# A change to a kernel

A Trainium2 kernel in raw Bass. Each change is traced through the code before it is run; then its result is given, and at the end why.

## The inputs

The reference program's inputs, by name, type and shape:

~~~text
x: float32 [1250, 768]
src: int32 [41250]
dst: int32 [41250]
L0_gnn_W: float32 [768, 768]
L0_gnn_b: float32 [768]
L1_gnn_W1: float32 [768, 1024]
L1_gnn_a_src1: float32 [4, 256]
L1_gnn_a_dst1: float32 [4, 256]
L1_gnn_b1: float32 [1024]
L1_gnn_g1: float32 [1024]
L1_gnn_be1: float32 [1024]
L1_gnn_Wr1: float32 [768, 1024]
L1_gnn_br1: float32 [1024]
L1_gnn_W2: float32 [1024, 768]
L1_gnn_a_src2: float32 [1, 768]
L1_gnn_a_dst2: float32 [1, 768]
L1_gnn_b2: float32 [768]
L1_gnn_g2: float32 [768]
L1_gnn_be2: float32 [768]
L1_gnn_Wr2: float32 [1024, 768]
L1_gnn_br2: float32 [768]
~~~

## The kernel

This version passes the check below. Parts that the changes do not touch are left out, as marked.

~~~python
from contextlib import ExitStack
import concourse.bass as bass
from concourse import mybir
P = 128
N = 1250
T = -(-N // P)
NP = T * P
LAST = N - (T - 1) * P
E = 41250
ET = -(-E // P)
D = 768
KD = D // P
H, HID = 4, 256
HC = H * HID
KH = HC // P
HS = HID + 2
XS = D + 2
WSCALE = 64.0
LN_EPS = 1e-5
SOFTMAX_EPS = 1e-16
SLOPE = 0.2
NEG_BIG = -3e38
WD = 16
NB = NP // WD
SUBS = P // WD
G = 6
GP = G // 2
KSLOTS, CSLOTS = 4, 3
ETP = -(-ET // G) * G
IOTAS = 8
TAIL = 1
PACK = 10
W_LAG = 2
HELD = 5
FETCH_LAG = 4
HS_FIRST = 3
def pieces_until(b):
    return max(0, min(b + 1 - W_LAG, KD)) if b < SUBS else KD + (b + 1 - SUBS) * ((T - 1) * KD - HELD) // (NB - SUBS)
def done_block(t):
    return next(b for b in range(NB) if pieces_until(b) >= (t + 1) * KD)
FETCH = {done_block(t) + 2: t + 2 for t in range(T - 2)}
G_SHIFT = 18
G_INVERSE = -(-2 ** G_SHIFT // G)
EG = -(-ET // P)
KS = 2 * NP
PAD_DST = 2000
RANGE_BIG = 1024.0
F16_EXACT = 2048
C1 = 5
W1C = C1 * P
PSLOTS = 5
ESLOTS = 6
LEAD = 2
EVICT_AT = 3
NORM_AT = {6: 0, 15: 1}
TR_AT = {8: 0, 17: 1}
H1_AT = {12: 0, 21: 1}
W2_AT = (17, 20, 24, 27, 30, 34, 36, 38)
DOT_AT = {12: 4, 20: 5, 28: 6, 36: 7}
EARLY_DOTS = KH - len(DOT_AT)
EARLY = len(NORM_AT)
LAYER2 = ["tr2", "x0", "tr3", "x1", "x2", "tr4", "x3", "tr5", "x4", "tr6", "r0", "x5", "tr7", "r1", "tr8", "x6", "tr9", "x7", "x8", "x9"]
AHEAD_R = 2
WR1_AT = {5: (0,), 6: (1, 2), 7: (3,), 8: (4, 5)}
C2 = 2
W2C = C1 * P
HALVES = T // C1
E2SLOTS, F2SLOTS = 4, 2
AHEAD = 2
PAIRS = 3
R2_AFTER = {1: 5, 4: 6, 7: 7, 10: 8, 13: 9}
ATT_BANKS = [[(ch * C1 + j) % 8 for j in range(C1)] for ch in range(H)]
ATT_BANKS += [[(4 + ch * C1 + j) % 6 for j in range(C1)] for ch in range(H)]
def bank_reader(ch, j):
    users = [c * C1 + i for c in range(ch) for i in range(C1) if ATT_BANKS[c][i] == ATT_BANKS[ch][j]]
    return users[-1] + 1 if users else 0
def bank_runs(ch):
    starts = [j for j in range(C1) if j == 0 or ATT_BANKS[ch][j] != ATT_BANKS[ch][j - 1] + 1] + [C1]
    return list(zip(starts, starts[1:]))
KB = 1024
def gnn_program(nc, x, src, dst, W0, b0, W1, a_src1, a_dst1, b1, g1, be1, Wr1, br1,
                W2, a_src2, a_dst2, b2, g2, be2, Wr2, br2, out):
    dt = mybir.dt
    f32, f16, bf16, i32, i16, u16 = dt.float32, dt.float16, dt.bfloat16, dt.int32, dt.int16, dt.uint16
    ALU, AX, ACT = mybir.AluOpType, mybir.AxisListType, mybir.ActivationFunctionType
    ds = bass.ds
    bytes_of = {f32: 4, i32: 4, f16: 2, bf16: 2, i16: 2, u16: 2}
    with ExitStack() as ctx:
        def sem(name):
            return ctx.enter_context(nc.semaphore(name))
        ARENA = 207 * KB
        arena = ctx.enter_context(nc.sbuf_tensor("arena", [P, ARENA // 4], f32))
        psum = ctx.enter_context(nc.psum_tensor("psum", [P, 8 * 512], f32))
        def at(byte, shape, dtype, parts=P):
            n = 1
            for s in shape:
                n *= s
            size = n * bytes_of[dtype]
            assert byte % 4 == 0 and byte + size <= ARENA, (byte, shape)
            v = arena[0:parts, byte // 4:byte // 4 + -(-size // 4)]
            if dtype != f32:
                v = v.bitcast(dtype)
            v = v[:, 0:n]
            if len(shape) == 2:
                v = v.rearrange("p (a b) -> p a b", a=shape[0])
            elif len(shape) == 3:
                v = v.rearrange("p (a b c) -> p a b c", a=shape[0], b=shape[1])
            return v
        pos = 0
        def small(shape, dtype, parts=P):
            nonlocal pos
            v = at(pos, shape, dtype, parts)
            n = 1
            for s in shape:
                n *= s
            pos += -(-n * bytes_of[dtype] // 4) * 4
            return v
        ident = small([P], f32)
        SELF = (T - 1) * WD
        ident_w = small([SELF + T * WD], f16)
        ident_h = ident_w[:, SELF:SELF + P]
        assert SELF >= P - WD and T * WD >= P
        ones_h = small([2], f16)
        half = small([T], f32)
# ... lines 125 to 148 left out
        w2a_lo = small([KH, 2], f16)
        ssum = small([C1], f32)
        rsum = small([C1], f32)
        n_groups = small([NB], i32, 1)
        thr = small([2], f32, NB)
# ... lines 154 to 158 left out
        CT = at(20 * KB, [T, NP], u16)
        assert T * NP * 2 == 25 * KB
        assert 4 * ETP <= 16 * 10 * T and pos >= late_pos + 16 * 10 * T
        less_h = at(125 * KB, [P], f16)
        tmm = at(125 * KB + 256, [2, EG], f32)
# ... lines 164 to 168 left out
        packed = at(late_pos + 4 * ETP, [NB], i32, 1)
        assert 4 * ETP + 4 * NB <= 16 * 10 * T + 8 * C1
        RING = G * (T * WD + P) * 2
        ring_key = [at(4 * KB + i * RING, [GP, T * WD, 2], f16) for i in range(KSLOTS)]
        ring_lo = [at(4 * KB + i * RING + G * T * WD * 2, [GP, P, 2], f16) for i in range(KSLOTS)]
        lo_io = at(125 * KB + 512, [P, 2], i16)
        KEY_IO = 4 * T * WD
        key_io = [at((17 * KB + 512 if j < SUBS // 2 else 92 * KB + 512 - SUBS // 2 * KEY_IO) + j * KEY_IO, [T * WD, 2], i16)
                  for j in range(SUBS)]
        assert KSLOTS * RING <= 13 * KB + 512 and SUBS // 2 * KEY_IO <= 2 * KB + 512
        xt_hi = at(95 * KB, [KD, NP], f16)
        xt_lo = at(110 * KB, [KD, NP], f16)
# ... lines 181 to 194 left out
        range_t, range_at, groups, g_tiles, g_latest, odd, first_up = [
            at(30 * KB + KB * i, [2 * NB if i == 0 else NB], i32, 1) for i in range(7)]
        wst0 = [at((70 + 3 * i) * KB, [D], f32) for i in range(KD)]
        c_hi = at(45 * KB, [T, NP], f16)
# ... lines 199 to 212 left out
        xl = [xl_pairs[h // 2][:, h % 2] for h in range(H)]
        a_junk = at(180 * KB, [8, HID], bf16)
        wr1_hi = at(126 * KB, [KD, HC], f16)
        wr1_lo = at(138 * KB, [KD, HC], f16)
# ... lines 217 to 222 left out
        att = [at((b + 4 * j) * KB, [HC], f32) for b in (95, 126) for j in range(C1)]
# ... lines 224 to 263 left out
        def bank(i, n=512, parts=P):
            return psum[0:parts, 512 * i:512 * i + n]
# ... lines 266 to 273 left out
        p_att = psum.rearrange("p (b n) -> p b n", b=8)
# ... lines 275 to 278 left out
        x1_d = nc.dram_tensor("x1_scratch", [T, P, D], f32).ap()
        r1_d = nc.dram_tensor("r1_scratch", [T, P, HC], f32).ap()
        r2_d = nc.dram_tensor("r2_scratch", [T, P, D], f32).ap()
        neg_d = nc.dram_tensor("neg_scratch", [P, T * NP], bf16).ap()
        as_d = nc.dram_tensor("as_scratch", [8 * NP], f32).ap()
        uv_d = nc.dram_tensor("uv_scratch", [8 * NP], f32).ap()
        def everywhere(row):
            return row.rearrange("(a n) -> a n", a=1).to_broadcast([P, row.shape[0]])
        S = {n: sem(n) for n in """
# ... lines 288 to 306 left out
            def steps_done(new=0):
                nonlocal here
                here += new
                return here + before
            def enter_loop(i, steps):
                nonlocal before
                outside = (here, before)
                before = before + i * steps
                return outside
            def leave_loop(outside, rounds, steps):
                nonlocal here, before
                assert here - outside[0] == steps, (here - outside[0], steps)
                here, before = outside[0] + rounds * steps, outside[1]
# ... lines 320 to 324 left out
        W_ROWS = [(W0, KD), (W1, KD), (Wr1, KD), (W2, KH), (Wr2, KH)]
        W_FIRST = [sum(k for _, k in W_ROWS[:i]) for i in range(5)]
        W_STAGE = [wst0, wst1, wstr1, wst2, wstr2]
        W_PARTS = [[[hi[:, k, :] for k in range(kn)], [lo[:, k, :] for k in range(kn)]]
                   for hi, lo, kn in ((w0_hi, w0_lo, KD), (w1_hi, w1_lo, KD), (wr1_hi, wr1_lo, KD))] + [
                       [[w2[k][:, m, 0:D] for k in range(KH)] for m in range(2)], [wr2_hi, wr2_lo]]
        PRODUCTS = [(step[0], int(step[-1])) for step in LAYER2 if step[0] != "t"] + [("r", t) for t in range(AHEAD_R, T)]
# ... lines 332 to 336 left out
        def _(sp):
# ... lines 338 to 344 left out
            def weights(i, ks=None):
                for k in ks if ks is not None else range(W_ROWS[i][1]):
                    q = W_FIRST[i] + k
                    slots = len(W_STAGE[i])
                    before = q - (slots if k >= slots else 6)
                    if before >= 0:
                        sp.wait_ge(S["w_hi"], before + 1)
                        sp.wait_ge(S["w_lo"], before + 1)
                    sp.dma_start(W_STAGE[i][k % slots], W_ROWS[i][0][k * P:(k + 1) * P, :]).then_inc(S[f"w_in{q % 6}"], 16)
# ... lines 354 to 371 left out
            def dot_row(k):
                if k >= EARLY_DOTS:
                    sp.wait_ge(S["w2a_ok"], k - 1)
                sp.dma_start(W2_DOTS[k][0], W2[k * P:(k + 1) * P, :]).then_inc(S[f"w2a_in{k % 2}"], 16)
# ... lines 376 to 383 left out
            def rows(c, h):
                sp.wait_ge(S["uv_free"], c * H + h + 1)
                for part in range(2):
                    sp.dma_start(uv_row[h % 2][part],
                                 everywhere(uv_d[(part * H + h) * NP + c * W1C:(part * H + h) * NP + (c + 1) * W1C])).then_inc(S[f"uvr{h % 2}"], 16)
            for t in range(T):
                if t == T - 2:
# ... lines 391 to 406 left out
            def residual(t):
                if t >= 2:
                    sp.wait_ge(S["h1_ok"], t - 1)
                sp.dma_start(r_ld[t % 2], r1_d[t]).then_inc(S[f"r_in{t % 2}"], 16)
# ... lines 411 to 444 left out
            def r2_store(t):
                sp.wait_ge(S["r2_sb"], t + 1)
                sp.dma_start(r2_d[t], r_early if t < AHEAD_R else r2_st[t % 2]).then_inc(S[f"r2_out{t % 2}"], 16)
            r2_store(0)
            sp.wait_ge(S["r2_out0"], 16)
# ... lines 450 to 478 left out
        def _(pool):
# ... lines 480 to 503 left out
            def param(name, row, slot, n=HC):
                pool.dma_start(par_rows[:, slot, 0:n], everywhere(row)).then_inc(S[name], 16)
# ... lines 506 to 527 left out
            for pair in xl_pairs:
                pool.memset(pair[:, :, :, HID:HID + 2], 1.0).then_inc(S["xl_ones"], 1)
            pool.wait_ge(S["x1_tr"], T)
            pool.wait_ge(S["x1_out"], 16 * T)
# ... lines 532 to 546 left out
            for t in range(T):
# ... lines 548 to 550 left out
                if t == EARLY:
                    pool.wait_ge(S["p_free"], 2 * H * T)
                    pool.wait_ge(S["w_lo"], W_FIRST[4])
                    pool.memset(xl2_hi[:, :, D:D + 2], 1.0).then_inc(S["xl2_ones"], 1)
# ... lines 555 to 558 left out
            def root(n, js):
                pool.wait_ge(S["ln2_var"], n + 1)
                pool.wait_ge(S["ln2_rstd"], n + 1)
                pool.tensor_tensor(rstd2[:, js], veps2[:, js], half[:, js], ALU.pow).then_inc(S["ln2_rstd"], 1)
# ... lines 563 to 569 left out
        def _(pe):
# ... lines 571 to 581 left out
            def transposes(t):
                pe.wait_ge(S[f"x_in{t}"], 16)
                if t >= 2:
                    pe.wait_ge(S["h_read"], t - 1)
                else:
                    pe.wait_ge(S["ident_ok"], 4)
                for k in range(KD):
                    last = pe.transpose(p_out[t % 2][:, k * P:(k + 1) * P], x_sb[:, t, k * P:(k + 1) * P], ident)
                last.then_inc(S["x_tr"], 1)
            def less_high(t):
                pe.wait_ge(S["xt_hi_ok"], t + 1)
                for a, b in ((0, 4), (4, KD)):
                    for k in range(a, b):
                        pe.matmul(p_out[t % 2][:, k * P:(k + 1) * P], x_sb[:, t, k * P:(k + 1) * P], ident,
                                  start=(k == a), stop=False, is_transpose=True)
                    last = pe.matmul(p_out[t % 2][:, a * P:b * P], less_h, xt_hi[:, a:b, t * P:(t + 1) * P], start=False, stop=True)
                last.then_inc(S["x_tr"], 1)
# ... lines 599 to 607 left out
            def product(o, lhs, rhs, t, kn, width, ks=None, begun=False):
                for k in ks or range(kn):
                    for n, part in enumerate(lhs):
                        for m, w in enumerate(rhs[:2 - n]):
                            for a in range(0, width, 512):
                                b = min(a + 512, width)
                                ins = pe.matmul(o[:, a:b], part[:, k, ds(t * P, P)], w[:, k, a:b],
                                                start=(not begun and k == 0 and n == 0 and m == 0), stop=(k == kn - 1 and n == 1))
                return ins
            NODE_PARTS = {"hh": (xt_hi, w0_hi), "lh": (xt_lo, w0_hi), "hl": (xt_hi, w0_lo)}
            BEGUN = {0: ("hh", "lh"), 1: ("hh",)}
            def node_parts(t, k, names, counted=False):
                for name in names:
                    part, w = NODE_PARTS[name]
                    for a, b in ((0, 512), (512, D)):
                        last = pe.matmul(p_out[t % 2][:, a:b], part[:, k, t * P:(t + 1) * P], w[:, k, a:b],
                                         start=(k == 0 and name == "hh"), stop=(k == KD - 1 and name == "hl"))
                        if counted:
                            last.then_inc(S["blk_done"], 1)
                            counted = False
                return last
# ... lines 629 to 633 left out
            def project_nodes(t, k, counted=False):
                if t == 0:
                    pe.wait_ge(S["w_lo"], k + 1)
                if k == 0:
                    pe.wait_ge(S["xt_lo_ok"], t + 1)
                last = node_parts(t, k, [name for name in NODE_PARTS if name not in BEGUN.get(t, ())], counted)
                if k == KD - 1:
                    last.then_inc(S["h_done"], 1)
# ... lines 642 to 661 left out
            def degrees(t):
                for n, made in ((0, "blk_free"), (1, "clo_ok")):
                    pe.wait_ge(S[made], t + 1 if n else (t + 1) * SUBS)
                    for k in range(T):
                        c = c_lo[:, t, k, :] if n else c_hi[:, k, t * P:(t + 1) * P]
                        last = pe.matmul(p_deg[:, n * T + t:n * T + t + 1], c, ones_h[:, 0:1], start=(k == 0), stop=(k == T - 1))
                last.then_inc(S["deg_done"], 1)
# ... lines 669 to 674 left out
            for b in range(NB):
# ... lines 676 to 683 left out
                if b == NB - 1:
                    assert not counted
                if j == SUBS - 1 and 1 <= t <= T - TAIL:
                    degrees(t - 1)
            for t in range(T - TAIL, T):
# ... lines 689 to 697 left out
            with pe.Fori(0, T // 2) as i:
                for par in range(2):
                    t = i * 2 + par
                    pe.wait_ge(S["gcn_read"], t + 1)
                    def aggregate(counts, k, low=False):
                        for n, part in enumerate((hs_hi, hs_lo)):
                            for a, b in ((0, 512), (512, D)):
                                ins = pe.matmul(p_out[par][:, a:b], counts, part[:, k, a:b],
                                                start=(not low and k == 0 and n == 0),
                                                stop=(not low and k == T - 1 and n == 1))
                        return ins
                    for k in range(T - 1):
                        pe.wait_ge(S["hs_lo_ok"], k + 1)
# ... lines 711 to 719 left out
            def slot_read(t, last):
                if last and last[0] == "neg":
                    pe.wait_ge(S["neg_ok"], last[1] + 1)
                elif last:
                    pe.wait_ge(S["x1t_lo_ok"], last[1] + 3)
            used = [None, None]
            for what, t, *k in X1_ORDER:
# ... lines 727 to 733 left out
                elif what == "neg":
# ... lines 735 to 738 left out
                    used[t % 2] = (what, t)
                elif what == "part":
                    if k[0] == 0:
                        if t == 0:
# ... lines 743 to 755 left out
            for t in range(T):
                o = p_x[t % 2]
                if t < 2:
                    pe.wait_ge(S["xl_read"], T + 1 + t)
                else:
                    pe.wait_ge(S["r1_read"], t - 1)
                for a in (0, 512):
# ... lines 763 to 773 left out
            def product2(o, t, rhs, ks=range(KH), width=D):
                for k in ks:
                    for n, part in enumerate((h1t_hi[t], h1t_lo[t])):
                        for m, w in enumerate(rhs[:2 - n]):
                            for a, b in ((0, 512), (512, width)):
                                ins = pe.matmul(o[:, a:b], part[:, k, :], w[k][:, a:b],
                                                start=(k == 0 and n == 0 and m == 0), stop=(k == KH - 1 and n == 1))
                return ins
            def xl2_tile(t):
                pe.wait_ge(S["h1t_lo_ok"], t + 1)
                product2(p_x[X2_SLOT[t]], t, W2_WIDE, range(KH), XS).then_inc(S["xl2_done"], 1)
            def h1_transposes(t):
                pe.wait_ge(S["h1_ok"], t + 1)
                if t:
                    pe.wait_ge(S["h1t_lo_ok"], t)
                for k in range(KH):
                    last = pe.transpose(p_h[:, k * P:(k + 1) * P], att[t][:, k * P:(k + 1) * P], ident)
                last.then_inc(S["h1_tr"], 1)
            def attend1(n):
                ch, k = n // T, n % T
                pe.wait_ge(S["pf_ok"], n + 1)
                for j in range(C1):
                    if k == 0 and bank_reader(ch, j):
                        pe.wait_ge(S["att_read"], bank_reader(ch, j))
                    elif ch == 0 and k == 0 and j in (2, 4):
                        pe.wait_ge(S["r1_read"], T - 2 + j // 2)
                    last = pe.matmul(p_att[:, ATT_BANKS[ch][j], 0:HID + 1], pf[n % PSLOTS][:, j * P:(j + 1) * P],
                                     xl[ch % H][:, k, 0:HID + 1], start=(k == 0), stop=(k == T - 1))
                last.then_inc(S["p_free"], 1)
            for n in range(H * T):
                attend1(n)
            for n in range(H * T):
                attend1(H * T + n)
                if n in TR_AT:
                    h1_transposes(TR_AT[n])
            def rows_of(column, tiles, o):
                for i, t in enumerate(tiles):
                    last = pe.matmul(o[:, i * P:(i + 1) * P], column[:, t:t + 1].to_broadcast([P, P]), ident, start=True, stop=True)
                return last
            def r2_first(t):
                product2(p_x[R2_SLOT[t]], t, W_PARTS[4], range(KH // 2))
            def r2_second(t):
                product2(p_x[R2_SLOT[t]], t, W_PARTS[4], range(KH // 2, KH)).then_inc(S["r2_done"], 1)
            def slot_free(i):
                if i < 2:
                    pe.wait_ge(S["att_read"], 2 * H * C1 - 2 * (1 - i))
                else:
                    what, t = PRODUCTS[i - 2]
                    pe.wait_ge(S["xl2_lo_ok" if what == "x" else "r2_sb"], t + 1)
            pe.wait_ge(S["w_lo"], W_FIRST[4])
            pe.wait_ge(S["w2x_ok"], 4)
            for step in LAYER2:
                t = int(step[-1])
                if step[:-1] == "tr":
                    h1_transposes(t)
                else:
                    slot_free(PRODUCTS.index((step[0], t)))
                    if step[0] == "x":
                        xl2_tile(t)
                    else:
                        pe.wait_ge(S["w_lo"], W_FIRST[4] + KH)
                        r2_first(t)
                        r2_second(t)
            for t in range(AHEAD_R, T):
                slot_free(PRODUCTS.index(("r", t)))
                r2_first(t)
                if t == AHEAD_R:
                    pe.wait_ge(S["as2_ok"], 1)
                    rows_of(asd[:, 0, :], range(8), p_as2[0])
                    rows_of(asd[:, 0, :], range(8, T), p_as2[1]).then_inc(S["as2_rows"], 1)
                elif t in UV2_AT:
                    half = UV2_AT.index(t)
                    pe.wait_ge(S["uv2_ok"], 1)
                    if half:
                        pe.wait_ge(S["uvr2"], 2)
                    for part in range(2):
                        last = rows_of(uv[:, part, :], range(half * C1, (half + 1) * C1), p_row2[part])
                    last.then_inc(S["uv2_rows"], 1)
                r2_second(t)
            pe.wait_ge(S["xl2_ones"], 1)
            pe.wait_ge(S["uvr2"], 2 * HALVES)
            for t in range(T):
# ... lines 856 to 858 left out
                if c >= 2:
                    pe.wait_ge(S["att2_read"], c - 1)
                for part in (((512, D), (0, 512)) if t == T - 1 else (None,)):
                    for k in range(T):
                        n = t // C1 * T + k
                        if t % C1 == 0:
                            pe.wait_ge(S["pl2_ok"], n + 1)
                        for m, (p, xl2, ones) in enumerate(((pp_hi, xl2_hi, 1), (pp_hi, xl2_lo, 0), (pp_lo, xl2_hi, 1))):
                            for a, b in ((part,) if part else ((0, 512), (512, D))):
                                b += ones if b == D else 0
                                last = pe.matmul(p_att2[c % 2][:, j, a:b], p[n][:, t % C1 * P:(t % C1 + 1) * P], xl2[:, k, a:b],
                                                 start=(k == 0 and m == 0), stop=(k == T - 1 and m == 2))
                    last.then_inc(S["att2_done"], 1)
        @block.scalar
        def _(act):
            def cast(out_, in_, signal, scale=1.0):
                act.activation(out_, in_, ACT.Copy, scale=scale).then_inc(signal, 1)
            def weights(i, ks=None):
                for k in ks if ks is not None else range(W_ROWS[i][1]):
                    q = W_FIRST[i] + k
                    act.wait_ge(S[f"w_in{q % 6}"], 16 * (q // 6 + 1))
                    cast(W_PARTS[i][0][k], W_STAGE[i][k % len(W_STAGE[i])], S["w_hi"], WSCALE)
            def xt_high(t):
                act.wait_ge(S["x_tr"], t + 1 if t < 2 else t + 3)
                cast(xt_hi[:, :, t * P:(t + 1) * P], p_out[t % 2].rearrange("p (k n) -> p k n", k=KD), S["xt_hi_ok"])
            def xt_rest(t):
                act.wait_ge(S["x_tr"], t + 3)
                cast(xt_lo[:, :, t * P:(t + 1) * P], p_out[t % 2].rearrange("p (k n) -> p k n", k=KD), S["xt_lo_ok"])
            def node_evict(t):
                act.wait_ge(S["h_done"], t + 1)
                cast(h_sb[:, t, :], p_out[t % 2], S["h_read"], 1 / WSCALE)
            xt_high(0)
            xt_high(1)
# ... lines 892 to 896 left out
            for b in range(NB):
                t, j = b // SUBS, b % SUBS
                act.wait_ge(S["blk_done"], b + 1)
                for m, signal in ((CT, "ct_ok"), (c_hi, "blk_free")):
                    cast(m[:, :, b * WD:(b + 1) * WD], p_c[b % CSLOTS].rearrange("p (k j) -> p k j", k=T), S[signal])
                if b in FETCH:
                    xt_high(FETCH[b])
# ... lines 904 to 907 left out
            for t in range(T):
                if t == HS_FIRST:
                    node_evict(T - 1)
                    act.wait_ge(S["h_read"], T)
                act.activation(hs_hi[:, t, :], h_sb[:, t, :], ACT.Copy, scale=dinv[:, t:t + 1]).then_inc(S["hs_hi_ok"], 1)
            act.wait_ge(S["hs_lo_ok"], T)
            weights(1)
            for what, t, *_ in X1_ORDER:
                if what == "tr":
                    act.wait_ge(S["x1_tr"], t + 1)
                    cast(x1t_hi[:, :, t * P:(t + 1) * P], p_tr[t % 2].rearrange("p (k n) -> p k n", k=KD), S["x1t_hi_ok"])
                elif what == "xl":
                    weights(2, WR1_AT.get(t, ()))
            act.sem_inc(S["uv_free"], 2)
            def r1_evict(t):
                act.wait_ge(S["r1_done"], t + 1)
                if t >= 2:
                    act.wait_ge(S[f"r1_out{t % 2}"], 16 * (t // 2))
                cast(r_st[t % 2], p_x[t % 2], S["r1_read"], 1 / WSCALE)
            act.wait_ge(S["xl_done"], T)
            for t in range(T - 1):
                r1_evict(t)
            def xl2_high(t):
                act.wait_ge(S["xl2_done"], t + 1)
                cast(xl2_hi[:, t, 0:D], p_x[X2_SLOT[t]][:, 0:D], S["xl2_hi_ok"], 1 / WSCALE)
            def h1_high(t):
                act.wait_ge(S["h1_tr"], t + 1)
                cast(h1t_hi[t], p_h.rearrange("p (k n) -> p k n", k=KH), S["h1t_hi_ok"])
            def evict(ch):
                act.wait_ge(S["rsum_ok"], ch + 1)
                for j in range(C1):
                    act.activation(att[ch // H * C1 + j][:, ch % H * HID:(ch % H + 1) * HID], p_att[:, ATT_BANKS[ch][j], 0:HID], ACT.Copy,
                                   scale=rsum[:, j:j + 1]).then_inc(S["att_read"], 1)
            def exps(n):
                ch, k, s = n // T, n % T, n % ESLOTS
                if k == EVICT_AT + LEAD + 1 and ch:
                    evict(ch - 1)
                act.wait_ge(S["larger_ok"], n + 1)
                act.activation(ee[s], ee[s], ACT.Exp, bias=as_s[:, ch % H, k:k + 1]).then_inc(S["ex_ok"], 1)
            for n in range(LEAD):
                exps(n)
            r1_evict(T - 1)
            for n in range(LEAD, H * T):
                exps(n)
            for n in range(H * T):
                if n in W2_AT:
                    k = W2_AT.index(n)
                    act.wait_ge(S["p_free"], (H + 1 + (k > 2) + (k == KH - 1)) * T)
                    weights(3, [k])
                    if k == KH - 1:
                        act.wait_ge(S["w2a_split"], 2)
                        for m, part in enumerate((w2a_hi, w2a_lo)):
                            cast(w2_rows[:, :, m, D:XS], part[:, 0:KH - 1, :], S["w2x_ok"])
                            cast(w2_last[:, m, D:XS], part[:, KH - 1, :], S["w2x_ok"])
                if n in H1_AT:
                    h1_high(H1_AT[n])
                exps(H * T + n)
            evict(2 * H - 1)
            h1_high(2)
            weights(4, [0, 1])
            xl2_high(0)
            h1_high(3)
            weights(4, [2, 3])
            xl2_high(1)
            weights(4, [4, 5])
            xl2_high(2)
            h1_high(4)
            weights(4, [6, 7])
            xl2_high(3)
            h1_high(5)
            xl2_high(4)
            h1_high(6)
            xl2_high(5)
            h1_high(7)
            h1_high(8)
            xl2_high(6)
            h1_high(9)
            for t in range(7, T):
                xl2_high(t)
            act.wait_ge(S["as2_rows"], 1)
            cast(as2_row[:, 0:1024], p_as2[0], S["asr2"])
            cast(as2_row[:, 1024:NP], p_as2[1], S["asr2"])
            def shift_rows(half):
                act.wait_ge(S["uv2_rows"], half + 1)
                for part, row in enumerate((u2_row, v2_row)):
                    cast(row[:, half * W2C:(half + 1) * W2C], p_row2[part], S["uvr2"])
            def exps2(n):
                half, k = n // T, n % T
                if k == 0:
                    act.wait_ge(S["uvr2"], 2 * (half + 1))
                if n >= E2SLOTS:
                    act.wait_ge(S["pl2_ok"], n - E2SLOTS + 1)
                if n >= F2SLOTS:
                    act.wait_ge(S["g2_ok"], n - F2SLOTS + 1)
                for e, row, a in ((ee1[n % E2SLOTS], u2_row, asd), (ee2[n % F2SLOTS], v2_row, as_s)):
                    act.activation(e, row[:, half * W2C:(half + 1) * W2C], ACT.Exp, bias=a[:, 0, k:k + 1]).then_inc(S["ex2_ok"], 1)
            def high2(n):
                if n == T:
                    act.wait_ge(S["r2_done"], C1)
                elif n == T + 8:
                    act.wait_ge(S["r2_done"], T)
                act.wait_ge(S["pf2_ok"], n + 1)
                cast(pp_hi[n], ee1[n % E2SLOTS], S["ph2_ok"])
            shift_rows(0)
            act.wait_ge(S["r2_out1"], 16)
# ... lines 1013 to 1021 left out
        def _(dve):
            steps_done, enter_loop, leave_loop = step_count()
            def weights(i, ks=None):
                for k in ks if ks is not None else range(W_ROWS[i][1]):
                    q = W_FIRST[i] + k
                    dve.wait_ge(S[f"w_in{q % 6}"], 16 * (q // 6 + 1))
                    dve.wait_ge(S["w_hi"], q + 1)
                    dve.scalar_tensor_tensor(W_PARTS[i][1][k], W_STAGE[i][k % len(W_STAGE[i])], WSCALE, W_PARTS[i][0][k],
                                             ALU.mult, ALU.subtract).then_inc(S["w_lo"], 1)
            dve.wait_ge(S["edges"], 96)
# ... lines 1032 to 1098 left out
            def xt_low(t):
                dve.wait_ge(S["xt_hi_ok"], t + 1)
                cols = slice(t * P, (t + 1) * P)
                dve.tensor_tensor(xt_lo[:, :, cols], p_out[t % 2].rearrange("p (k n) -> p k n", k=KD), xt_hi[:, :, cols],
                                  ALU.subtract).then_inc(S["xt_lo_ok"], 1)
# ... lines 1104 to 1106 left out
            def one_hots(b):
# ... lines 1108 to 1110 left out
                dve.reg_alu(r0, r0, (1 << PACK) - 1, ALU.bitwise_and)
                first, end = dve.snap(r0, min_val=0, max_val=2 * ETP - G), dve.snap(r1, min_val=G, max_val=2 * ETP)
                with dve.Fori(first, end, G) as tile:
                    g = nc.s_assert_within(tile, 0, 2 * ETP - G, skip_runtime_bounds_check_because="the loop ends at 2 ETP at most, in steps of G from its start")
                    def pairs(v, width):
                        return v[:, ds(g, G)].rearrange("p (a c) -> p a c", c=2).unsqueeze(2).to_broadcast([P, GP, width, 2])
                    dve.wait_ge(S[f"keys_free{slot}"], counts[slot])
                    dve.tensor_tensor(ring_lo[slot], lo_io.unsqueeze(1).to_broadcast([P, GP, P, 2]), pairs(lo_s, P), ALU.is_equal)
# ... lines 1119 to 1121 left out
            def low_counts(t):
                dve.wait_ge(S["blk_free"], (t + 1) * SUBS)
                cols = slice(t * P, (t + 1) * P)
                dve.tensor_tensor(c_lo[:, t], CT[:, :, cols], c_hi[:, :, cols], ALU.subtract).then_inc(S["clo_ok"], 1)
            for b in range(NB):
                t, j = b // SUBS, b % SUBS
                if t and j == 0:
                    dve.wait_ge(S["key_shift"], t)
                one_hots(b)
                if W_LAG <= b < W_LAG + KD:
                    weights(0, [b - W_LAG])
                if j == SUBS // 2 and t + 1 < T:
                    dve.wait_ge(S["blk_done"], t * SUBS)
                    dve.tensor_scalar(key_s[(t + 1) % 2], key_s[t % 2], float(-P), None, ALU.add).then_inc(S["key_shift"], 1)
                if b - FETCH_LAG in FETCH:
                    xt_low(FETCH[b - FETCH_LAG])
                if j == SUBS // 2 + 2 and 1 <= t <= T - TAIL:
                    low_counts(t - 1)
            for t in range(T - TAIL, T):
# ... lines 1141 to 1156 left out
            def moments(y, width, signal):
                for m in range(2):
                    ins = dve.bn_stats(stats[:, m, :], y[:, m * width // 2:(m + 1) * width // 2])
                ins.then_inc(S["dve"], 1)
                dve.wait_ge(S["dve"], steps_done(1))
                dve.bn_aggr(mv, stats.rearrange("p a b -> p (a b)")).then_inc(S["dve"], 1)
                dve.wait_ge(S["dve"], steps_done(1))
                dve.tensor_scalar(veps, mv[:, 1:2], LN_EPS, None, ALU.add).then_inc(signal, 1)
            def x1t_low(t):
                dve.wait_ge(S["x1t_hi_ok"], t + 1)
                dve.tensor_tensor(x1t_lo[:, :, t * P:(t + 1) * P], p_tr[t % 2].rearrange("p (k n) -> p k n", k=KD),
                                  x1t_hi[:, :, t * P:(t + 1) * P], ALU.subtract).then_inc(S["x1t_lo_ok"], 1)
# ... lines 1169 to 1184 left out
            def mask(t):
                dve.wait_ge(S["neg_tr"], t + 1)
                dve.tensor_scalar(neg[:, t, :], p_neg[t % 2], 0.0, NEG_BIG, ALU.is_equal, ALU.mult).then_inc(S["neg_ok"], 1)
            def max_as(row, col, t, out_, mask):
                dve.wait_ge(S["dve"], steps_done() - 1)
                dve.tensor_tensor_reduce(out=out_, in0=mask, in1=row, scale=1.0, scalar=NEG_BIG,
                                         op0=ALU.add, op1=ALU.max, accum_out=mx[:, col, t:t + 1]).then_inc(S["dve"], 1)
                steps_done(1)
            def project(t, heads, width, psum_, junk_, rows=(0, 1)):
                if t:
                    dve.wait_ge(S["dve"], steps_done())
                for j in range(2 * heads):
                    a = slice(j % heads * width, (j % heads + 1) * width)
                    ins = dve.tensor_tensor_reduce(out=junk_[:, j, :], in0=psum_[:, a], in1=par_rows[:, rows[j // heads], a], scale=1.0,
                                                   scalar=0.0, op0=ALU.mult, op1=ALU.add, accum_out=asd_w[:, j, t:t + 1])
                ins.then_inc(S["dve"], 1)
                steps_done(1)
            dve.wait_ge(S["par_a1s"], 16)
            dve.wait_ge(S["par_a1d"], 16)
            def xl_evict(t):
                for i, pair in enumerate(xl_pairs):
                    cols = slice(2 * i * HID, 2 * (i + 1) * HID)
                    ins = dve.scalar_tensor_tensor(pair[:, :, t, 0:HID], p_x[t % 2][:, cols].rearrange("p (h n) -> p h n", h=2), 1 / WSCALE,
                                                   par_rows[:, 2, cols].rearrange("p (h n) -> p h n", h=2), ALU.mult, ALU.add)
                ins.then_inc(S["xl_read"], 1)
            for what, t, *_ in X1_ORDER:
                if what == "tr" and t:
                    x1t_low(t)
                elif what == "neg":
                    mask(t)
                elif what == "xl":
                    if t == 1:
                        dve.wait_ge(S["par_b1"], 16)
                        xl_evict(0)
                    dve.wait_ge(S["xl_done"], t + 1)
                    project(t, H, HID, p_x[t % 2], a_junk)
                    if t:
                        xl_evict(t)
                    weights(2, WR1_AT.get(t, ()))
            dve.wait_ge(S["dve"], steps_done())
            dve.tensor_scalar(asd, asd_w, 1 / WSCALE, None, ALU.mult).then_inc(S["as_ok"], 1)
            dve.wait_ge(S["as_ok"], 1)
            dve.tensor_scalar(as_s, asd[:, 0:H, :], SLOPE, None, ALU.mult).then_inc(S["dve"], 1)
            dve.wait_ge(S["dve"], steps_done(1))
            dve.wait_ge(S["as_tr"], 1)
            dve.tensor_copy(rows_sb, p_rows).then_inc(S["as_rows"], 1)
            dve.tensor_scalar(asd[:, 0:H, :], asd[:, 0:H, :], 1 - SLOPE, None, ALU.mult).then_inc(S["dve"], 1)
            dve.wait_ge(S["dve"], steps_done(1))
            def w2_dot(k):
                dve.wait_ge(S[f"w2a_in{k % 2}"], 16 * (k // 2 + 1))
                if k:
                    dve.wait_ge(S["w2a_ok"], k)
                for j, row in enumerate((3, 2)):
                    ins = dve.tensor_tensor_reduce(out=W2_DOTS[k][1], in0=W2_DOTS[k][0], in1=par_rows[:, row, 0:D], scale=1.0, scalar=0.0,
                                                   op0=ALU.mult, op1=ALU.add, accum_out=asd_w[:, j, k:k + 1])
                    if j == 0:
                        ins.then_inc(S["dve"], 1)
                        dve.wait_ge(S["dve"], steps_done(1))
                ins.then_inc(S["w2a_ok"], 1)
            dve.wait_ge(S["par_a2s"], 16)
            dve.wait_ge(S["par_a2d"], 16)
            dve.wait_ge(S["xl_done"], T)
            for h in range(H):
                dve.wait_ge(S[f"asr{h % 3}"], 16 * (1 + h // 3))
                for t in range(T):
                    max_as(as_row[h % 3], h, t, junk[t % 2], neg[:, t, :])
                if h == 0:
                    dve.wait_ge(S["dve"], steps_done())
                    dve.sem_inc(S["max_ok"], 1)
            dve.wait_ge(S["dve"], steps_done())
            def shifts(heads, signal):
                ad, z, m = asd[:, heads:2 * heads, :], zz[:, 0:heads, :], mm[:, 0:heads, :]
                dve.tensor_tensor(z, mx[:, 0:heads, :], ad, ALU.add).then_inc(S["dve"], 1)
                dve.wait_ge(S["dve"], steps_done(1))
                dve.scalar_tensor_tensor(m, z, SLOPE, z, ALU.mult, ALU.max).then_inc(S["dve"], 1)
                dve.wait_ge(S["dve"], steps_done(1))
                dve.tensor_tensor(uv[:, 0:heads, :], ad, m, ALU.subtract).then_inc(S["dve"], 1)
                dve.wait_ge(S["dve"], steps_done(1))
                dve.scalar_tensor_tensor(uv[:, heads:2 * heads, :], ad, SLOPE, m, ALU.mult, ALU.subtract).then_inc(signal, 1)
            shifts(H, S["uv_ok"])
            dve.wait_ge(S["uv_tr"], 1)
            dve.wait_ge(S["as_dram"], 16)
            dve.tensor_copy(rows_sb, p_rows).then_inc(S["uv_rows"], 1)
            for k in range(EARLY_DOTS):
                w2_dot(k)
            dve.wait_ge(S["w2a_ok"], EARLY_DOTS)
            def w2_dots_split():
                dots = asd_w[:, 0:2, 0:KH].rearrange("p j k -> p k j")
                dve.wait_ge(S["w2a_ok"], KH)
                dve.tensor_scalar(w2a_hi, dots, WSCALE, None, ALU.mult).then_inc(S["w2a_split"], 1)
                dve.wait_ge(S["w2a_split"], 1)
                dve.scalar_tensor_tensor(w2a_lo, dots, WSCALE, w2a_hi, ALU.mult, ALU.subtract).then_inc(S["w2a_split"], 1)
            def xl2_low(t):
                p = p_x[X2_SLOT[t]]
                dve.wait_ge(S["xl2_hi_ok"], t + 1)
                dve.tensor_scalar(asd[:, 0:2, t:t + 1].rearrange("p j a -> p (j a)"), p[:, D:XS], 1 / WSCALE, None, ALU.mult).then_inc(S["dve"], 1)
                steps_done(1)
                dve.scalar_tensor_tensor(xl2_lo[:, t, 0:D], p[:, 0:D], 1 / WSCALE, xl2_hi[:, t, 0:D],
                                         ALU.mult, ALU.subtract).then_inc(S["xl2_lo_ok"], 1)
            def sums(ch):
                dve.wait_ge(S["p_free"], (ch + 1) * T)
                for a, b in bank_runs(ch):
                    first = ATT_BANKS[ch][a]
                    dve.tensor_scalar(ssum[:, a:b], p_att[:, first:first + b - a, HID:HID + 1].rearrange("p j n -> p (j n)"),
                                      SOFTMAX_EPS, None, ALU.add).then_inc(S["dve"], 1)
                dve.wait_ge(S["dve"], steps_done(len(bank_runs(ch))))
                if ch:
                    dve.wait_ge(S["att_read"], ch * C1)
                dve.reciprocal(rsum, ssum).then_inc(S["rsum_ok"], 1)
            def larger(n):
                ch, k, s = n // T, n % T, n % ESLOTS
                if k == 0:
                    dve.wait_ge(S[f"uvr{ch % 2}"], (ch // 2 + 1) * 32)
                if n >= ESLOTS:
                    dve.wait_ge(S["pf_ok"], n - ESLOTS + 1)
                u_row, v_row = uv_row[ch % 2]
                dve.scalar_tensor_tensor(ee[s], u_row, asd[:, ch % H, k:k + 1], v_row, ALU.add, ALU.max).then_inc(S["larger_ok"], 1)
                if k == T - 1:
                    dve.wait_ge(S["larger_ok"], n + 1)
                    dve.sem_inc(S["uv_free"], 1)
            def make_weights(n):
                ch, k, s = n // T, n % T, n % ESLOTS
                if n + LEAD < 2 * H * T:
                    larger(n + LEAD)
                if k == EVICT_AT and ch:
                    sums(ch - 1)
                if n >= PSLOTS:
                    dve.wait_ge(S["p_free"], n - PSLOTS + 1)
                dve.wait_ge(S["ex_ok"], n + 1)
                dve.scalar_tensor_tensor(pf[n % PSLOTS], ee[s], 1.0, CT[:, k, ds(ch // H * W1C, W1C)],
                                         ALU.min, ALU.mult).then_inc(S["pf_ok"], 1)
            def norm_start(t):
                y = att[t]
                dve.wait_ge(S["att_read"], (t // C1 * H + H - 1) * C1 + t % C1 + 1)
                moments(y, HC, S["ln_var"])
                dve.scalar_tensor_tensor(y, y, mv[:, 0:1], par_rows[:, 1, :], ALU.subtract, ALU.mult).then_inc(S["dve"], 1)
                steps_done(1)
            def norm_end(t):
                y = att[t]
                dve.wait_ge(S["ln_rstd"], t + 2)
                dve.wait_ge(S["dve"], steps_done())
                dve.scalar_tensor_tensor(y, y, rstd, par_rows[:, 0, :], ALU.mult, ALU.add).then_inc(S["dve"], 1)
                dve.wait_ge(S["dve"], steps_done(1))
                dve.wait_ge(S[f"r_in{t % 2}"], (t // 2 + 1) * 16)
                dve.scalar_tensor_tensor(y, y, 0.0, r_ld[t % 2], ALU.max, ALU.add).then_inc(S["h1_ok"], 1)
            def h1_low(t):
                dve.wait_ge(S["h1t_hi_ok"], t + 1)
                dve.tensor_tensor(h1t_lo[t], p_h.rearrange("p (k n) -> p k n", k=KH), h1t_hi[t], ALU.subtract).then_inc(S["h1t_lo_ok"], 1)
            dve.wait_ge(S["neg_out"], 16)
            for n in range(LEAD):
                larger(n)
            for n in range(H * T):
                if n in DOT_AT:
                    w2_dot(DOT_AT[n])
                make_weights(n)
            w2_dots_split()
            dve.wait_ge(S["par_g1"], 16)
            dve.wait_ge(S["par_be1"], 16)
            for n in range(H * T):
                if n - 1 in W2_AT:
                    weights(3, [W2_AT.index(n - 1)])
                if n in H1_AT:
                    h1_low(H1_AT[n])
                if n in NORM_AT:
                    norm_start(NORM_AT[n])
                make_weights(H * T + n)
                if n in NORM_AT:
                    norm_end(NORM_AT[n])
            def xb_sum(t):
                xb = r_early if t < AHEAD_R else xb_ld[t % 2]
                dve.wait_ge(S[f"xb_in{t % 2}"], 16 * (t // 2 + 1))
                dve.tensor_tensor(xb, xb, par_rows[:, 3, 0:D], ALU.add).then_inc(S["dve"], 1)
                dve.wait_ge(S["dve"], steps_done(1))
            def r2_evict(t):
                dve.wait_ge(S["r2_done"], t + 1)
                if t >= 2:
                    dve.wait_ge(S[f"r2_out{t % 2}"], 16 * (t // 2))
                to, xb = (r_early, r_early) if t < AHEAD_R else (r2_st[t % 2], xb_ld[t % 2])
                dve.scalar_tensor_tensor(to, p_x[R2_SLOT[t]][:, 0:D], 1 / WSCALE, xb, ALU.mult, ALU.add).then_inc(S["r2_sb"], 1)
            norm_start(2)
# ... lines 1365 to 1416 left out
            dve.wait_ge(S["asr2"], 16 + 2)
            def max2(first, end):
                for i in range(first, end):
                    dve.wait_ge(S[f"x_in{i}"], 32)
                    max_as(as2_row, 0, i, junk2[i % 2], neg2[i])
# ... lines 1422 to 1432 left out
            def low2(n):
                dve.wait_ge(S["ph2_ok"], n + 1)
                dve.tensor_tensor(pp_lo[n], ee1[n % E2SLOTS], pp_hi[n], ALU.subtract).then_inc(S["pl2_ok"], 1)
# ... lines 1436 to 1451 left out
            LAST_CUTS = (0, 512, D)
            def spread(j, part, ends):
                for m in part:
                    ins = dve.bn_stats(stats2[:, j, m * 6:(m + 1) * 6], y2[j][:, ends[m]:ends[m + 1]])
                return ins
            def moments2(js, pieces):
                for j in js:
                    ins = dve.bn_aggr(mv2[:, j, :], stats2[:, j, 0:6 * pieces])
                ins.then_inc(S["dve"], 1)
                dve.wait_ge(S["dve"], steps_done(1))
                dve.tensor_scalar(veps2[:, js[0]:js[-1] + 1], mv2[:, js[0]:js[-1] + 1, 1:2].rearrange("p j a -> p (j a)"), LN_EPS, None,
                                  ALU.add).then_inc(S["ln2_var"], 1)
            HALF_CUTS = (0, D // 2, D)
            def finish(first, end, n, read):
                js = [t % C2 for t in range(first, end)]
                c, a, b = first // C2, js[0], js[-1] + 1
                acc = p_att2[c % 2]
                dve.wait_ge(S["att2_done"], end)
                dve.tensor_scalar(ssum[:, a:b], acc[:, a:b, D:D + 1].rearrange("p j n -> p (j n)"), SOFTMAX_EPS, None, ALU.add).then_inc(S["dve"], 1)
                dve.wait_ge(S["dve"], steps_done(1))
                dve.reciprocal(rsum[:, a:b], ssum[:, a:b]).then_inc(S["dve"], 1)
                dve.wait_ge(S["dve"], steps_done(1))
                if end < T:
# ... lines 1475 to 1520 left out
_INS = ["x", "src", "dst", "L0_gnn_W", "L0_gnn_b", "L1_gnn_W1", "L1_gnn_a_src1", "L1_gnn_a_dst1", "L1_gnn_b1",
        "L1_gnn_g1", "L1_gnn_be1", "L1_gnn_Wr1", "L1_gnn_br1", "L1_gnn_W2", "L1_gnn_a_src2", "L1_gnn_a_dst2",
        "L1_gnn_b2", "L1_gnn_g2", "L1_gnn_be2", "L1_gnn_Wr2", "L1_gnn_br2"]
def kernel(**inputs):
# ... lines 1525 to 1530 left out
    for name in _INS:
        a = _np.ascontiguousarray(inputs[name])
        arrays[f"in_{name}_dram"] = a
        args.append(nc.dram_tensor(f"in_{name}_dram", a.shape, _mybir.dt.from_np(a.dtype), kind="ExternalInput").ap())
    out = nc.dram_tensor("out_dram", (N, D), _mybir.dt.float32, kind="ExternalOutput").ap()
# ... lines 1536 to 1539 left out
~~~

## The check

Each version is built for the chip and then run in the instruction-level simulator with its race detector on. The run must end, and the outputs must be finite and agree with the reference within bounds. A version can fail by a data race, a semaphore race, a deadlock, NaN or inf, wrong values, a read of memory that it has not written, or a refusal by the build. The simulator fills memory that was never written with NaN and refuses most reads of bytes that still belong to an earlier tile.

## Change 1, to the kernel above

~~~diff
--- before.py
+++ after.py
@@ -51,11 +51,11 @@
 PSLOTS = 5
 ESLOTS = 6
 LEAD = 2
-EVICT_AT = 3
-NORM_AT = {6: 0, 15: 1}
-TR_AT = {8: 0, 17: 1}
-H1_AT = {12: 0, 21: 1}
-W2_AT = (17, 20, 24, 27, 30, 34, 36, 38)
+EVICT_AT, SUMS_AT, SCALE_AT = 4, 5, 8
+NORM_AT = {9: 0, 18: 1}
+TR_AT = {11: 0, 20: 1}
+H1_AT = {15: 0, 24: 1}
+W2_AT = (17, 21, 23, 27, 30, 33, 36, 38)
 DOT_AT = {12: 4, 20: 5, 28: 6, 36: 7}
 EARLY_DOTS = KH - len(DOT_AT)
 EARLY = len(NORM_AT)
@@ -73,7 +73,9 @@
 ATT_BANKS += [[(4 + ch * C1 + j) % 6 for j in range(C1)] for ch in range(H)]
 def bank_reader(ch, j):
     users = [c * C1 + i for c in range(ch) for i in range(C1) if ATT_BANKS[c][i] == ATT_BANKS[ch][j]]
-    return users[-1] + 1 if users else 0
+    return banks_read(users[-1] // C1, users[-1] % C1 + 1) if users else 0
+def banks_read(ch, n):
+    return ch * 2 * C1 + n
 def bank_runs(ch):
     starts = [j for j in range(C1) if j == 0 or ATT_BANKS[ch][j] != ATT_BANKS[ch][j - 1] + 1] + [C1]
     return list(zip(starts, starts[1:]))
@@ -816,7 +818,7 @@
                 product2(p_x[R2_SLOT[t]], t, W_PARTS[4], range(KH // 2, KH)).then_inc(S["r2_done"], 1)
             def slot_free(i):
                 if i < 2:
-                    pe.wait_ge(S["att_read"], 2 * H * C1 - 2 * (1 - i))
+                    pe.wait_ge(S["att_read"], banks_read(2 * H - 1, C1 - 2 * (1 - i)))
                 else:
                     what, t = PRODUCTS[i - 2]
                     pe.wait_ge(S["xl2_lo_ok" if what == "x" else "r2_sb"], t + 1)
@@ -934,14 +936,24 @@
                 act.wait_ge(S["h1_tr"], t + 1)
                 cast(h1t_hi[t], p_h.rearrange("p (k n) -> p k n", k=KH), S["h1t_hi_ok"])
             def evict(ch):
+                act.wait_ge(S["p_free"], (ch + 1) * T)
+                for a, b in bank_runs(ch):
+                    first = ATT_BANKS[ch][a]
+                    act.activation(ssum[:, a:b], p_att[:, first:first + b - a, HID:HID + 1].rearrange("p j n -> p (j n)"), ACT.Copy)
+                for j in range(C1):
+                    cast(att[ch // H * C1 + j][:, ch % H * HID:(ch % H + 1) * HID], p_att[:, ATT_BANKS[ch][j], 0:HID], S["att_read"])
+            def scale(ch):
                 act.wait_ge(S["rsum_ok"], ch + 1)
+                act.wait_ge(S["att_read"], banks_read(ch, C1))
                 for j in range(C1):
-                    act.activation(att[ch // H * C1 + j][:, ch % H * HID:(ch % H + 1) * HID], p_att[:, ATT_BANKS[ch][j], 0:HID], ACT.Copy,
-                                   scale=rsum[:, j:j + 1]).then_inc(S["att_read"], 1)
+                    part = att[ch // H * C1 + j][:, ch % H * HID:(ch % H + 1) * HID]
+                    act.activation(part, part, ACT.Copy, scale=rsum[:, j:j + 1]).then_inc(S["att_read"], 1)
             def exps(n):
                 ch, k, s = n // T, n % T, n % ESLOTS
-                if k == EVICT_AT + LEAD + 1 and ch:
+                if k == EVICT_AT and ch:
                     evict(ch - 1)
+                if k == SCALE_AT and ch:
+                    scale(ch - 1)
                 act.wait_ge(S["larger_ok"], n + 1)
                 act.activation(ee[s], ee[s], ACT.Exp, bias=as_s[:, ch % H, k:k + 1]).then_inc(S["ex_ok"], 1)
             for n in range(LEAD):
@@ -964,6 +976,7 @@
                 exps(H * T + n)
             evict(2 * H - 1)
             h1_high(2)
+            scale(2 * H - 1)
             weights(4, [0, 1])
             xl2_high(0)
             h1_high(3)
@@ -1241,8 +1254,6 @@
                         ins.then_inc(S["dve"], 1)
                         dve.wait_ge(S["dve"], steps_done(1))
                 ins.then_inc(S["w2a_ok"], 1)
-            dve.wait_ge(S["par_a2s"], 16)
-            dve.wait_ge(S["par_a2d"], 16)
             dve.wait_ge(S["xl_done"], T)
             for h in range(H):
                 dve.wait_ge(S[f"asr{h % 3}"], 16 * (1 + h // 3))
@@ -1265,6 +1276,8 @@
             dve.wait_ge(S["uv_tr"], 1)
             dve.wait_ge(S["as_dram"], 16)
             dve.tensor_copy(rows_sb, p_rows).then_inc(S["uv_rows"], 1)
+            dve.wait_ge(S["par_a2s"], 16)
+            dve.wait_ge(S["par_a2d"], 16)
             for k in range(EARLY_DOTS):
                 w2_dot(k)
             dve.wait_ge(S["w2a_ok"], EARLY_DOTS)
@@ -1282,14 +1295,9 @@
                 dve.scalar_tensor_tensor(xl2_lo[:, t, 0:D], p[:, 0:D], 1 / WSCALE, xl2_hi[:, t, 0:D],
                                          ALU.mult, ALU.subtract).then_inc(S["xl2_lo_ok"], 1)
             def sums(ch):
-                dve.wait_ge(S["p_free"], (ch + 1) * T)
-                for a, b in bank_runs(ch):
-                    first = ATT_BANKS[ch][a]
-                    dve.tensor_scalar(ssum[:, a:b], p_att[:, first:first + b - a, HID:HID + 1].rearrange("p j n -> p (j n)"),
-                                      SOFTMAX_EPS, None, ALU.add).then_inc(S["dve"], 1)
-                dve.wait_ge(S["dve"], steps_done(len(bank_runs(ch))))
-                if ch:
-                    dve.wait_ge(S["att_read"], ch * C1)
+                dve.wait_ge(S["att_read"], banks_read(ch, C1))
+                dve.tensor_scalar(ssum, ssum, SOFTMAX_EPS, None, ALU.add).then_inc(S["dve"], 1)
+                dve.wait_ge(S["dve"], steps_done(1))
                 dve.reciprocal(rsum, ssum).then_inc(S["rsum_ok"], 1)
             def larger(n):
                 ch, k, s = n // T, n % T, n % ESLOTS
@@ -1306,7 +1314,7 @@
                 ch, k, s = n // T, n % T, n % ESLOTS
                 if n + LEAD < 2 * H * T:
                     larger(n + LEAD)
-                if k == EVICT_AT and ch:
+                if k == SUMS_AT and ch:
                     sums(ch - 1)
                 if n >= PSLOTS:
                     dve.wait_ge(S["p_free"], n - PSLOTS + 1)
@@ -1315,7 +1323,7 @@
                                          ALU.min, ALU.mult).then_inc(S["pf_ok"], 1)
             def norm_start(t):
                 y = att[t]
-                dve.wait_ge(S["att_read"], (t // C1 * H + H - 1) * C1 + t % C1 + 1)
+                dve.wait_ge(S["att_read"], banks_read(t // C1 * H + H - 1, C1 + t % C1 + 1))
                 moments(y, HC, S["ln_var"])
                 dve.scalar_tensor_tensor(y, y, mv[:, 0:1], par_rows[:, 1, :], ALU.subtract, ALU.mult).then_inc(S["dve"], 1)
                 steps_done(1)
~~~

### Trace

1. The hunks in order.
- Constants: `EVICT_AT, SUMS_AT, SCALE_AT = 4, 5, 8`; later `NORM_AT`, `TR_AT`, `H1_AT`; `W2_AT` entries 1, 2 and 5 move.
- `banks_read(ch, n) = ch * 2 * C1 + n`, used in `bank_reader`: `att_read` now counts 10 per chunk.
- `slot_free`: PE waits on `att_read` for the layer-2 slots.
- ACT `evict`: copies PSUM column 256 into `ssum`, then five unscaled casts into `att`. New `scale`: in-place multiply by `rsum`. `exps` calls both.
- ACT tail: `scale(2 * H - 1)` after `h1_high(2)`.
- DVE: the `par_a2s`/`par_a2d` waits move below `rows_sb`.
- DVE `sums`: reads `ssum` from SBUF, waits on `att_read`, one `dve` increment; called at k = 5.
- DVE `norm_start`: new `att_read` value.

2. Count of `att_read`. ACT is the only incrementer. `evict(0)` gives 1..5, `scale(0)` 6..10, `evict(1)` 11..15, `scale(7)` ends at 80. Within chunk ch+1, evict comes at k = 4 and scale at k = 8, so the two alternate strictly. `banks_read(ch, C1)` is 10ch+5 (evict complete) and `banks_read(ch, C1 + j + 1)` is scale j complete. Every printed wait uses this formula, so the numbers agree.

3. Can PE overwrite a bank that ACT still reads? Chunk 1 uses banks 5,6,7,0,1; chunk 0 used 0..4. For bank 0 (j = 3), users[-1] = 0, so PE waits for `banks_read(0, 1)` = 1. The `ssum` copy of that bank was issued earlier on ACT than the cast that makes 1. The Trainium skill says the ScalarE queue is strict FIFO and that an engine-attached update fires on completion. The copies carry no increment of their own, so the claim rests on ACT completing in order; the same copies are tiny and precede five 256-wide casts. For chunk 4 (banks 4,5,0,1,2), bank 4 was last used by chunk 2 at j = 2: wait 23. Bank 0 by chunk 3, j = 1: wait 32. `scale` touches no PSUM.

4. Is the copy operand legal? `p_att[:, first:first + b - a, HID:HID + 1]` is the same view DVE read, fp32 from PSUM, step 512. ScalarE reads PSUM and writes SBUF. Column 256 is written, since the matmul covers `0:HID + 1`. Chunk 1 has runs (0,3) and (3,5), which fill all five columns of `ssum` between them. Legal and fully written.

5. Read after write on `ssum`: ACT copies, then casts with `att_read`; DVE waits for 10ch+5, the last cast. Then `dve.tensor_scalar(ssum, ssum, ...)` with one increment and `steps_done(1)`, one for one, before the `reciprocal`. The `dve` accounting holds, whereas the old one added the run count.

6. Write after read on `ssum` and `rsum`. ACT's `evict(ch+1)` writes `ssum` after `scale(ch)`, which waited for `rsum_ok` ≥ ch+1, signalled by the reciprocal that reads `ssum`. DVE's next `rsum` write waits for 10(ch+1)+5, above the 10ch+10 of `scale(ch)`. The removed `att_read` wait of `sums` is thus subsumed. In `finish`, DVE rewrites both much later; `norm_start(9)` demands `banks_read(7, 10)` = 80, after all ACT uses.

7. In-place scaling: `act.wait_ge(S["att_read"], banks_read(ch, C1))` orders the casts before the reads of `part`. Norm of tile 0 needs chunk 3's scale j = 0: `banks_read(3, 6)` = 36. Tile 1 needs 37. Head chunks 0..2 come earlier in the same count.

8. Cycle in the steady loop? Take chunk 1, n = 10 on. ACT reaches `evict(0)` before `exps(14)`; it has done `exps(13)`, whose `larger(13)` comes in `make_weights(11)`. That needs `p_free` 7: free. `evict(0)` waits `p_free` 10, met by `attend1(9)`. PE's `attend1(10)` may stop on `att_read`, which `evict(0)` supplies. DVE at n = 14 waits `p_free` 10 and `ex_ok` 15, both available. At n = 15, DVE issues `larger(17)`, then `sums(0)`: `att_read` 5 has come. ACT then runs exps 15..17 (larger 17 is out) and waits in `scale(0)` for `rsum_ok` 1, given at DVE n = 15. No loop closes.

9. Norm and transposes, second half. DVE n = 9 (48 done, so `ex_ok` 49, so `scale(3)` was issued): 36 arrives. `norm_end(0)` follows `make_weights(49)`. PE transposes after `attend1(51)`, ACT's `h1_high(0)` before `exps(55)`, DVE's `h1_low(0)` before `make_weights(55)`; `larger(54)` came in n = 12. No wait points forward. The second set, 18, 20, 24, has the same spacing. `p_h` takes two banks outside the 0..5 of chunks 4..7; `h1_ok` implies `att_read` 36, so chunk 3's bank 7 has been read.

10. `W2_AT`: k = 2 at n = 23 waits `p_free` 50; k = 3 at 27 waits 60; k = 7 at 38 waits 70. All lie well behind PE at those points (63, 67, 78). DVE runs its low part one trip later (18, 22, 24, 28, 31, 34, 37, 39), all below 40. At n = 24 DVE does weights k = 2 first, whose `w_hi` ACT gives at n = 23. Could SP's order, `residual(t)` against `weights(3)`, now block? `h1_ok` 2 moves from n = 15 to n = 18, while W2 k = 0 stays at 17; a `residual(3)` issued ahead of W2 row 0 would block. The call order on SP is left out, so this stays a residual risk.

11. The tail. `evict(7)` waits `p_free` 80 only. `h1_high(2)` needs `h1_tr` 3, hence `norm_end(2)`; `norm_start(2)` waits for 38, long met. The old `evict(7)` needed `rsum_ok` 8 ahead of `h1_high(2)`, so the passing DVE order had `sums(7)` ahead of anything waiting on `h1_high(2)`. Now `sums(7)` needs 75, which `evict(7)` gives first. `scale(7)` follows and waits for `rsum_ok` 8. A norm of tile 5 waits for 76, needing `h1_high(2)`, which does not need `h1_low(2)`. PE's `slot_free` waits 73 and 75: casts j = 0..2, then all five, as 38 and 40 meant before.

12. The moved `par_a2s` waits. The first reader of slots 3 and 2 is `w2_dot`, still after them; `max_as` and `shifts` do not use `par_rows`. A DVE write cannot depend on the removed position in the printed lines.

13. Order lost in `att`: `evict(0)` used to follow DVE's `sums(0)` at n = 13, hence `w2_dot(4)` at 12. Now it follows `larger(13)` at n = 11 only. Does `W2_DOTS[4]` share bytes with `att[0..4]` (95 to 115 KB)? Its address is not printed. Later dots at 20, 28, 36 run while `att[0..4]` is live, so two alternating late buffers cannot lie there; dot 4 having a place of its own there is improbable. Dots 0..3 end before the loop.

14. Weighing: all printed counts, buffer reuses and waits close. The riskiest new access is DVE's read of `ssum` copied by ACT without its own increment; it is closed by `dve.wait_ge(S["att_read"], banks_read(ch, C1))` on later casts of the FIFO engine. Unprinted SP order and the dot buffers leave some doubt. The forecast is a pass.

Verdict before the run: it passes the check (chance of passing: 77 in 100).

### Result

The version deadlocked.

~~~text
DeadlockException: Deadlock detected!
simulate(): machine quiescent with 34 timeline(s) still parked — deadlock:
  core 0 I-10910: parked on SemWait { wait: SyncWait { sync_type: semaphore, id: 197, ant_name: Some("h1t_hi_ok"), wait_mode: sem_ge_imm, wait_value: Some(2), wait_reg: None }, receive_overhead_ns: 7 }
  core 0 I-236: parked on SemWait { wait: SyncWait { sync_type: semaphore, id: 145, ant_name: Some("w_hi"), wait_mode: sem_ge_imm, wait_value: Some(22), wait_reg: None }, receive_overhead_ns: 0 }
  core 0 I-451: parked on SemWait { wait: SyncWait { sync_type: semaphore, id: 193, ant_name: Some("ln_var"), wait_mode: sem_ge_imm, wait_value: Some(3), wait_reg: None }, receive_overhead_ns: 8 }
  core 0 I-4683: parked on SemWait { wait: SyncWait { sync_type: semaphore, id: 192, ant_name: Some("att_read"), wait_mode: sem_ge_imm, wait_value: Some(51), wait_reg: None }, receive_overhead_ns: 29 }
  core 0 I-7155: parked on SemWait { wait: SyncWait { sync_type: semaphore, id: 196, ant_name: Some("h1_tr"), wait_mode: sem_ge_imm, wait_value: Some(2), wait_reg: None }, receive_overhead_ns: 8 }
[cut]
~~~

## Trying a fix

The visible waits form a cycle; the message is cut. PE waits for att_read 51 = banks_read(5, 1): bank 3 at chunk 6, j = 1, inside attend1(60). Only evict(5) supplies it, within exps(64), second-half trip 24. ACT reaches h1_high(1) first in that trip and waits for h1_tr 2. `TR_AT` puts h1_transposes(1) after trip 20, hence behind attend1(60). DVE's h1_low(1) waits for h1t_hi_ok 2. The changed entries `20: 1` and `24: 1`, with EVICT_AT = 4, close it. A repair must separate the transposes from evict(5): trip 19 puts them behind attend1(59), before chunk 6. Moving H1_AT to 25 would also do, but moves two engines. The pair 11/15 is sound: evict(4) comes at trip 14, before h1_high(0).

~~~diff
--- before.py
+++ after.py
@@ -54,5 +54,5 @@
 EVICT_AT, SUMS_AT, SCALE_AT = 4, 5, 8
 NORM_AT = {9: 0, 18: 1}
-TR_AT = {11: 0, 20: 1}
+TR_AT = {11: 0, 19: 1}
 H1_AT = {15: 0, 24: 1}
 W2_AT = (17, 21, 23, 27, 30, 33, 36, 38)
~~~

At trip 19 the transposes need h1_ok 2 from trip 18 and h1t_lo_ok 1 from trip 15; neither needs evict(5). ACT can then pass h1_high(1) and evict chunk 5, releasing att_read 51. Only PE order moves, no semaphore count or address. The remaining risk is in the tail, where the left-out DVE lines call sums(7), and in buffers whose addresses are left out, since evictions now come earlier. A pass is likely. Chance of passing: 84 in 100.

The patched version passed the check.

The pass confirms that trip 19 breaks the cycle, and that nothing behind it fails this check; the patched version was not run on a chip. It is a cure: PE's order changes, with no wait or count added. It gives up one trip of room between `norm_end(1)`, in trip 18, and the second transposes. Setting `H1_AT` to 25, the other place named, was not tested, and neither was any hunk alone.

## Why change 1 failed

The rule comes from the code: each engine runs its own stream in order, so a wait ahead of the instruction that feeds it, directly or through other engines, never ends. A chip would hang too, since the cycle lies in the semaphores and issue order.

In the passing kernel the second transposes followed `attend1(57)`, still chunk 5, and ACT reached `h1_high(1)` ahead of `exps(61)`, five trips before `evict(5)` at `exps(66)`.

The trace in hindsight. Step 9 went wrong: "No wait points forward. The second set, 18, 20, 24, has the same spacing." The gaps are equal, but the places within a chunk are not. The first set has its transposes at k = 1 of chunk 5 and its ACT copy one trip after `evict(4)`. The second has its transposes at k = 0 of chunk 6 and its ACT copy in the very trip of the eviction, ahead of it.

Step 3 worked out the bank waits of chunks 1 and 4 only, and step 8 the loop of chunk 1 only. Running `bank_reader(6, 1)` and reading the order of the `H1_AT` test and `exps` on ACT shows the cycle. All these lines are printed. Step 14 repeats the error when it says that all waits close. Step 10 also puts PE at 63 when ACT is at trip 23: `attend1(60)` cannot complete before `evict(5)` in trip 24, so `p_free` is at most 60 there. The wait at that trip is for 50, so this slip did not cause the failure, but the same bank wait lies behind it.

The SP order of step 10 and the dot buffers of step 13 were not the failure; the patched version keeps both as they were.

To carry over. When an eviction and a cross-engine handoff move within one unrolled loop, place each on its chunk and k on every engine, and check that no wait ahead of the eviction in its engine's stream, in the same trip or an earlier one, depends on work that the eviction must first release.
